# A change to a kernel

A Trainium2 kernel in Tile for eight cores. Each change is traced through the code before it is run; then its result is given, and at the end why.

## The inputs

From the reference program:

~~~python
kernel_name = 'mk_perceiver_d1_seqx_r2_f9faf3'
~~~

The reference program's inputs, by name, type and shape, before any split over the cores:

~~~text
x: bfloat16 [16, 64, 512]
ctx_1024: bfloat16 [16, 512, 512]
L0_xattn_Wq: bfloat16 [512, 1024]
L0_xattn_bq: bfloat16 [1024]
L0_xattn_Wk: bfloat16 [512, 1024]
L0_xattn_bk: bfloat16 [1024]
L0_xattn_Wv: bfloat16 [512, 1024]
L0_xattn_bv: bfloat16 [1024]
L0_xattn_Wo: bfloat16 [1024, 512]
L0_xattn_bo: bfloat16 [512]
L0_xattn_ln_gamma: bfloat16 [512]
L0_xattn_ln_beta: bfloat16 [512]
L0_attn_Wq: bfloat16 [512, 512]
L0_attn_bq: bfloat16 [512]
L0_attn_Wk: bfloat16 [512, 512]
L0_attn_bk: bfloat16 [512]
L0_attn_Wv: bfloat16 [512, 512]
L0_attn_bv: bfloat16 [512]
L0_attn_Wo: bfloat16 [512, 512]
L0_attn_bo: bfloat16 [512]
L0_ffn_W1: bfloat16 [8, 512, 2048]
L0_ffn_b1: bfloat16 [8, 2048]
L0_ffn_W2: bfloat16 [8, 2048, 512]
L0_ffn_b2: bfloat16 [8, 512]
L0_ffn_Wr: bfloat16 [512, 8]
L0_ffn_br: bfloat16 [8]
~~~

## The kernel

This version passes the check below. Parts that the changes do not touch are left out, as marked.

~~~python
import numpy as np
import concourse.bass as bass
import concourse.tile as tile
from concourse import mybir
from concourse.libnrt import (
    PhysicalAddress,
    get_dma_mask_from_physical,
    logical_to_physical_core_id,
)
BF = mybir.dt.bfloat16
F32 = mybir.dt.float32
I32 = mybir.dt.int32
ACT = mybir.ActivationFunctionType
ALU = mybir.AluOpType
AX = mybir.AxisListType
ALL = ("core_a", "core_b", "hbm")
BIG = 4096.0
def input_shard_spec():
    return {
        "x": (ALL, None, None),
        "ctx_1024": (ALL, None, None),
        "L0_ffn_W1": (("core_a", "core_b"), None, None),
        "L0_ffn_b1": (("core_a", "core_b"), None),
        "L0_ffn_W2": (("core_a", "core_b"), None, None),
        "L0_ffn_b2": (("core_a", "core_b"), None),
    }
def _consts():
    import ml_dtypes
    ident = np.eye(128)
    tri = np.triu(np.ones((128, 128)), 1)
    ones = np.ones((128, 128))
    iota = np.tile(np.arange(128)[None, :], (128, 1))
    cb = np.concatenate([ident, tri, ones, iota], axis=1).astype(ml_dtypes.bfloat16)
# ... lines 34 to 44 left out
    cf = np.concatenate(
        [np.tile(a, (4, 1)) for a in (cos * s, sin * s, cos, sin)], axis=1
    ).astype(np.float32)
    return cb, cf
def _route(arm, targets):
    first = arm.logical - arm.logical % 8
    node4 = arm.node_id_4 & 1
# ... lines 52 to 67 left out
def kernel(tc, ins, outs):
# ... lines 69 to 71 left out
    cb_d = nc.inline_tensor(cb_np, name="cb_table")
    cf_d = nc.inline_tensor(cf_np, name="cf_table")
    out = outs[0]
    ins = {k: v[tuple(slice(None) for _ in v.shape)] for k, v in ins.items()}
    out = out[tuple(slice(None) for _ in out.shape)]
    import contextlib
    with contextlib.ExitStack() as st:
        const = st.enter_context(tc.tile_pool(name="const", bufs=1))
        wpool = st.enter_context(tc.tile_pool(name="wpool", bufs=1))
        keep = st.enter_context(tc.tile_pool(name="keep", bufs=1))
        small = st.enter_context(tc.tile_pool(name="small", bufs=4))
        xallf = keep.tile([128, 4, 264], F32, name="xallf")
        xall = xallf[:, :, 0:256].bitcast(BF)
        prt = keep.tile([128, 4, 512], BF, name="prt")
        fin = keep.tile([128, 8, 512], BF, name="fin")
        nc.gpsimd.memset(fin[:], 0.0)
        cc = st.enter_context(
            tc.collective(replica_groups=groups, shared_outs=[xallf[:], prt[:], fin[:]], sems=3)
        )
        cb = const.tile([128, 512], BF, name="cb")
        cf = const.tile([128, 256], F32, name="cf")
        nc.scalar.dma_start(out=cb[:], in_=cb_d[:, :])
        ident, tri, ones, iota = (cb[:, i * 128 : (i + 1) * 128] for i in range(4))
        xin = keep.tile([128, 512], BF, name="xin")
        nc.sync.dma_start(out=xin[:], in_=ins["x"].rearrange("b s d -> (b s) d"))
        ctxn = wpool.tile([128, 8, 512], BF, name="ctxn")
        ctx_v = ins["ctx_1024"].rearrange("b (r p) d -> p (b r) d", p=128)
        wkq = wpool.tile([128, 2, 4, 1024], BF, name="wkq", tag="wkq")
        wk = wkq[:, 0, :, :]
        wq = wkq[:, 1, :, :]
        wk_v = ins["L0_xattn_Wk"].rearrange("(k p) n -> p k n", p=128)
        nc.sync.dma_start(out=ctxn[:, 0:4, :], in_=ctx_v[:, 0:4, :])
        nc.sync.dma_start(out=wk[:, :, 0:512], in_=wk_v[:, :, 0:512])
        brow = const.tile([128, 128], BF, name="brow")
        nc.gpsimd.memset(brow[:], 0.0)
        boff = 0
        bpos = {}
        for nm, rows in (
            ("L0_xattn_bq", 8),
# ... lines 111 to 113 left out
        ):
            nc.scalar.dma_start(
                out=brow[boff : boff + rows, :], in_=ins[nm].rearrange("(r f) -> r f", f=128)
            )
            bpos[nm] = boff
            boff += rows
        bpos["b1"] = boff
        nc.scalar.dma_start(
            out=brow[boff : boff + 32, :],
            in_=ins["L0_ffn_b1"].rearrange("e (r f) -> (e r) f", f=128),
        )
        nc.sync.dma_start(out=ctxn[:, 4:8, :], in_=ctx_v[:, 4:8, :])
        nc.sync.dma_start(out=wk[:, :, 512:1024], in_=wk_v[:, :, 512:1024])
        nc.sync.dma_start(out=wq, in_=ins["L0_xattn_Wq"].rearrange("(k p) n -> p k n", p=128))
        wv = wpool.tile([128, 4, 1024], BF, name="wv")
        nc.sync.dma_start(out=wv[:], in_=ins["L0_xattn_Wv"].rearrange("(k p) n -> p k n", p=128))
        wo = wpool.tile([128, 8, 512], BF, name="wo")
        nc.sync.dma_start(out=wo[:], in_=ins["L0_xattn_Wo"].rearrange("(k p) n -> p k n", p=128))
        def bcast(nm, ap):
            t = const.tile([128, 512], BF, name=nm)
            nc.scalar.dma_start(out=t[:], in_=ap.unsqueeze(0).to_broadcast([128, 512]))
            return t
        bo_b = bcast("bo_b", ins["L0_xattn_bo"])
        ga_b = bcast("ga_b", ins["L0_xattn_ln_gamma"])
        be_b = bcast("be_b", ins["L0_xattn_ln_beta"])
        abo_b = bcast("abo_b", ins["L0_attn_bo"])
        b2_b = [bcast(f"b2_b{e}", ins["L0_ffn_b2"][e, :]) for e in range(2)]
        nc.scalar.dma_start(out=cf[:], in_=cf_d[:, :])
        aw = {}
        for nm in ("Wq", "Wk", "Wv", "Wo"):
            t = wpool.tile([128, 4, 512], BF, name="a" + nm)
            nc.sync.dma_start(
                out=t[:], in_=ins["L0_attn_" + nm].rearrange("(k p) n -> p k n", p=128)
            )
            aw[nm] = t
        abr = const.tile([1, 2, 2, 512], BF, name="abr")
        nc.scalar.dma_start(out=abr[:, 0, 0, :], in_=ins["L0_attn_bq"].unsqueeze(0))
        nc.scalar.dma_start(out=abr[:, 1, 0, :], in_=ins["L0_attn_bk"].unsqueeze(0))
        wr = const.tile([128, 4, 8], BF, name="wr")
        nc.scalar.dma_start(out=wr[:], in_=ins["L0_ffn_Wr"].rearrange("(k p) n -> p k n", p=128))
        brr = const.tile([1, 8], BF, name="brr")
        nc.scalar.dma_start(out=brr[:], in_=ins["L0_ffn_br"].unsqueeze(0))
        w1 = []
        w2 = []
        def load_w1(e):
            t = wpool.tile([128, 4, 2048], BF, name=f"w1_{e}")
            w1.append(t)
            v = ins["L0_ffn_W1"][e, :, :].rearrange("(k p) n -> p k n", p=128)
            nc.sync.dma_start(out=t[:], in_=v)
        def load_w2(e, tag):
            t = wpool.tile([128, 16, 512], BF, name=f"w2_{e}", tag=tag)
            w2.append(t)
            v = ins["L0_ffn_W2"][e, :, :].rearrange("(k p) n -> p k n", p=128)
            nc.sync.dma_start(out=t[:], in_=v)
        load_w1(0)
        load_w2(0, "w2a")
        load_w1(1)
        asw = {}
        for i, nm in enumerate(("Wq", "Wk")):
            t = wpool.tile([128, 4, 512], BF, name="s" + nm)
            src = aw[nm][:].rearrange("p k (c two) -> p (k c) two", two=2)
            dst = t[:].rearrange("p k (c two) -> p (k c) two", two=2)
            nc.gpsimd.tensor_copy(out=dst[:, :, 0], in_=src[:, :, 1])
            nc.gpsimd.tensor_copy(out=dst[:, :, 1], in_=src[:, :, 0])
            asw[nm] = t
            src = abr[:, i, 0, :].rearrange("p (c two) -> p c two", two=2)
            dst = abr[:, i, 1, :].rearrange("p (c two) -> p c two", two=2)
            nc.gpsimd.tensor_copy(out=dst[:, :, 0], in_=src[:, :, 1])
            nc.gpsimd.tensor_copy(out=dst[:, :, 1], in_=src[:, :, 0])
        mhalf = const.tile([128, 1], F32, name="mhalf")
        nc.gpsimd.memset(mhalf[:], -0.5)
        def ln_stats(src):
            stt = small.tile([128, 6], F32, name="stt")
            nc.vector.bn_stats(out=stt[:], in_=src)
            mv = small.tile([128, 2], F32, name="mv")
            nc.vector.bn_aggr(out=mv[:], in_=stt[:])
            rstd = small.tile([128, 1], F32, name="rstd")
            nc.vector.tensor_scalar_add(out=rstd[:], in0=mv[:, 1:2], scalar1=1e-5)
            nc.gpsimd.tensor_tensor(out=rstd[:], in0=rstd[:], in1=mhalf[:], op=ALU.pow)
            return mv, rstd
        def normalize(dst, src, mv, rstd):
            nc.vector.tensor_scalar(
                out=dst, in0=src, scalar1=mv[:, 0:1], scalar2=rstd[:],
                op0=ALU.subtract, op1=ALU.mult,
            )
        x1 = keep.tile([128, 512], F32, name="x1")
        with (
            tc.tile_pool(name="xa", bufs=1) as xa,
            tc.tile_pool(name="xw", bufs=3) as xw,
            tc.tile_pool(name="pp", bufs=3, space=bass.MemoryType.PSUM) as pp,
            tc.tile_pool(name="pt", bufs=2, space=bass.MemoryType.PSUM) as ptp,
            tc.tile_pool(name="ps", bufs=2, space=bass.MemoryType.PSUM) as psp,
            tc.tile_pool(name="po", bufs=1, space=bass.MemoryType.PSUM) as pop,
        ):
            bt_ps = ptp.tile([128, 128], BF, name="bt_ps", tag="tr")
            nc.tensor.transpose(bt_ps[:], brow[:], ident)
            bt = const.tile([128, 128], F32, name="bt")
            nc.vector.tensor_copy(out=bt[:], in_=bt_ps[:])
            bq8 = const.tile([128, 8], F32, name="bq8")
            nc.vector.tensor_scalar_mul(bq8[:], bt[:, 0:8], 0.125)
            mv, rstd = ln_stats(xin[:])
            xn = xa.tile([128, 512], F32, name="xn")
            normalize(xn[:], xin[:], mv, rstd)
            xnb = xa.tile([128, 512], BF, name="xnb")
            nc.vector.tensor_copy(out=xnb[:], in_=xn[:])
            xnT = xa.tile([128, 4, 128], BF, name="xnT")
            tp = ptp.tile([128, 4, 128], BF, name="tp", tag="tr")
            for k in range(4):
                nc.tensor.transpose(tp[:, k, :], xnb[:, k * 128 : (k + 1) * 128], ident)
            nc.vector.tensor_scalar_mul(out=xnT[:], in0=tp[:], scalar1=0.125)
            ctxT = xa.tile([128, 4, 1024], BF, name="ctxT")
            for r in range(8):
                tp = ptp.tile([128, 4, 128], BF, name="tp", tag="tr")
                for k in range(4):
                    nc.tensor.transpose(tp[:, k, :], ctxn[:, r, k * 128 : (k + 1) * 128], ident)
                (nc.vector.tensor_copy if r % 2 else nc.scalar.copy)(
                    out=ctxT[:, :, r * 128 : (r + 1) * 128], in_=tp[:]
                )
            qbd = xa.tile([128, 8, 2, 128], BF, name="qbd")
            nc.gpsimd.memset(qbd[:], 0.0)
            for jj in range(2):
                qp = pp.tile([128, 4, 2, 64], F32, name="qp", tag="big")
# ... lines 236 to 244 left out
                for h in range(2):
                    pr = slice(64 * h, 64 * h + 64)
                    nc.vector.tensor_tensor(
                        out=qbd[pr, jj * 4 : jj * 4 + 4, :, 64 * h : 64 * h + 64],
                        in0=qp[pr, :, :, :],
                        in1=bq8[pr, jj * 4 : jj * 4 + 4].unsqueeze(2).unsqueeze(3).to_broadcast([64, 4, 2, 64]),
                        op=ALU.add,
                    )
            V = xa.tile([128, 8, 1024], BF, name="V")
            oT = xa.tile([128, 8, 128], BF, name="oT")
            ev = 0
            for b in range(2):
                for r in range(4):
                    rr = b * 4 + r
                    for hf in range(2):
                        vp = pp.tile([128, 512], F32, name="vp", tag="big")
                        for k in range(4):
                            nc.tensor.matmul(
                                vp[:],
                                lhsT=ctxT[:, k, rr * 128 : (rr + 1) * 128],
                                rhs=wv[:, k, hf * 512 : (hf + 1) * 512],
                                start=k == 0,
                                stop=k == 3,
                            )
                        (nc.vector.tensor_copy if ev % 2 else nc.scalar.copy)(
                            out=V[:, rr, hf * 512 : (hf + 1) * 512], in_=vp[:]
                        )
                        ev += 1
                for j in range(8):
                    kp = pp.tile([128, 512], F32, name="kp", tag="big")
                    for k in range(4):
                        nc.tensor.matmul(
                            kp[:],
                            lhsT=wk[:, k, j * 128 : (j + 1) * 128],
                            rhs=ctxT[:, k, b * 512 : (b + 1) * 512],
                            start=k == 0,
                            stop=k == 3,
                        )
                    kc = xw.tile([128, 512], BF, name="kc")
                    bkc = bt[:, bpos["L0_xattn_bk"] + j : bpos["L0_xattn_bk"] + j + 1]
                    if ev % 2:
                        nc.vector.tensor_scalar_add(out=kc[:], in0=kp[:], scalar1=bkc)
                    else:
                        nc.scalar.activation(out=kc[:], in_=kp[:], func=ACT.Identity, bias=bkc)
                    ev += 1
                    sp = psp.tile([128, 512], F32, name="sp", tag="s")
                    nc.tensor.matmul(sp[:], lhsT=qbd[:, j, b, :], rhs=kc[:], start=True, stop=True)
                    nmax = small.tile([128, 1], F32, name="nmax")
                    nc.vector.tensor_reduce(
                        out=nmax[:], in_=sp[:], axis=AX.X, op=ALU.max, negate=True
                    )
                    P = xw.tile([128, 512], BF, name="P")
                    rs = small.tile([128, 1], F32, name="rs")
                    nc.scalar.activation(
                        out=P[:], in_=sp[:], func=ACT.Exp, bias=nmax[:], accum_out=rs[:]
                    )
                    ri = small.tile([128, 1], F32, name="ri")
                    nc.vector.reciprocal(out=ri[:], in_=rs[:])
                    dg = xw.tile([128, 128], BF, name="dg")
                    nc.vector.tensor_scalar_mul(out=dg[:], in0=ident, scalar1=ri[:])
                    pt = psp.tile([128, 4, 128], F32, name="ptt", tag="s")
                    for kt in range(4):
                        nc.tensor.matmul(
                            pt[:, kt, :],
                            lhsT=P[:, kt * 128 : (kt + 1) * 128],
                            rhs=dg[:],
                            start=True,
                            stop=True,
                        )
                    PT = xw.tile([128, 4, 128], BF, name="PT")
                    (nc.vector.tensor_copy if ev % 2 else nc.scalar.copy)(out=PT[:], in_=pt[:])
                    op_ = pop.tile([128, 128], F32, name="op_", tag="o")
                    for kt in range(4):
                        nc.tensor.matmul(
                            op_[:],
                            lhsT=V[:, b * 4 + kt, j * 128 : (j + 1) * 128],
                            rhs=PT[:, kt, :],
                            start=kt == 0,
                            stop=kt == 3,
                        )
                    for h in range(2):
                        pr = slice(64 * h, 64 * h + 64)
                        c0 = bpos["L0_xattn_bv"] + j
                        nc.vector.tensor_scalar_add(
                            out=oT[pr, j, b * 64 : b * 64 + 64],
                            in0=op_[pr, 64 * h : 64 * h + 64],
                            scalar1=bt[pr, c0 : c0 + 1],
                        )
            yp = pp.tile([128, 512], F32, name="yp", tag="big")
            for j in range(8):
                nc.tensor.matmul(yp[:], lhsT=oT[:, j, :], rhs=wo[:, j, :], start=j == 0, stop=j == 7)
            res = xa.tile([128, 512], F32, name="res")
            nc.gpsimd.tensor_add(out=res[:], in0=xn[:], in1=bo_b[:])
            nc.vector.tensor_add(out=res[:], in0=res[:], in1=yp[:])
            mv, rstd = ln_stats(res[:])
            normalize(res[:], res[:], mv, rstd)
            xb = xa.tile([128, 512], F32, name="xb")
            nc.gpsimd.tensor_add(out=xb[:], in0=xin[:], in1=be_b[:])
            nc.vector.tensor_mul(out=res[:], in0=res[:], in1=ga_b[:])
            nc.vector.tensor_add(out=x1[:], in0=res[:], in1=xb[:])
        load_w2(1, "wkq")
        x2 = keep.tile([128, 512], F32, name="x2")
        with (
            tc.tile_pool(name="sa", bufs=1) as sa,
            tc.tile_pool(name="qps", bufs=4, space=bass.MemoryType.PSUM) as qps,
            tc.tile_pool(name="sps", bufs=1, space=bass.MemoryType.PSUM) as sps,
            tc.tile_pool(name="tps", bufs=2, space=bass.MemoryType.PSUM) as tps,
        ):
            mv, rstd = ln_stats(x1[:])
            xnb = sa.tile([128, 512], BF, name="xnb2")
            normalize(xnb[:], x1[:], mv, rstd)
            nc.gpsimd.tensor_add(out=x1[:], in0=x1[:], in1=abo_b[:])
            xnT = sa.tile([128, 4, 192], BF, name="xnT2")
            tp = tps.tile([128, 4, 128], BF, name="tp2", tag="t")
# ... lines 359 to 362 left out
            qb2 = sa.tile([128, 4, 4, 128], BF, name="qb2")
            nc.gpsimd.memset(qb2[:], 0.0)
            k2 = sa.tile([128, 4, 128], BF, name="k2")
            for i, nm in enumerate(("Wq", "Wk")):
                pss = []
                for sw, W in ((0, aw[nm]), (1, asw[nm])):
                    ps = qps.tile([128, 4, 128], F32, name="qk_ps", tag="q")
                    for j in range(4):
# ... lines 371 to 378 left out
                        nc.tensor.matmul(
                            ps[:, j, :],
                            lhsT=abr[:, i, sw, j * 128 : (j + 1) * 128],
                            rhs=ones[0:1, :],
                            start=False,
                            stop=True,
# ... lines 385 to 387 left out
                for sw in range(2):
                    t = sa.tile([128, 4, 2, 64], BF, name=f"rt{i}{sw}")
# ... lines 390 to 411 left out
            vbd = sa.tile([128, 2, 8, 64], BF, name="vbd")
            nc.gpsimd.memset(vbd[:], 0.0)
            for sw in range(2):
                vp = qps.tile([128, 512], F32, name="v2p", tag="q")
# ... lines 416 to 429 left out
            S = sps.tile([128, 16, 64], F32, name="S2")
# ... lines 431 to 439 left out
            mx = small.tile([128, 16], F32, name="mx")
            P2f = sa.tile([128, 16, 64], F32, name="P2f")
            P2 = sa.tile([128, 16, 64], BF, name="P2")
            sm = small.tile([128, 16], F32, name="sm")
# ... lines 444 to 461 left out
            pt2 = sa.tile([128, 8, 128], BF, name="pt2")
            for g in range(2):
                tp = tps.tile([128, 4, 128], BF, name="tp3", tag="t")
# ... lines 465 to 473 left out
            cps = qps.tile([128, 4, 128], F32, name="cps", tag="q")
# ... lines 475 to 483 left out
            cT = sa.tile([128, 4, 128], BF, name="cT")
# ... lines 485 to 491 left out
            yp = qps.tile([128, 512], F32, name="yp2", tag="q")
            for j in range(4):
                nc.tensor.matmul(
                    yp[:], lhsT=cT[:, j, :], rhs=aw["Wo"][:, j, :], start=j == 0, stop=j == 3
                )
            nc.vector.tensor_add(out=x2[:], in0=yp[:], in1=x1[:])
            mv, rstd = ln_stats(x2[:])
            x3 = sa.tile([128, 512], F32, name="x3")
            normalize(x3[:], x2[:], mv, rstd)
            xsf = keep.tile([128, 264], F32, name="xsf")
            xs = xsf[:, 0:256].bitcast(BF)
            nc.scalar.copy(out=xs, in_=x3[:])
            xl = sa.tile([128, 512], BF, name="xl")
            nc.vector.tensor_sub(out=xl[:], in0=x3[:], in1=xs)
            xrT = sa.tile([128, 2, 4, 128], BF, name="xrT")
            for i, src in enumerate((xs, xl[:])):
                tp = tps.tile([128, 4, 128], BF, name="tp4", tag="t")
# ... lines 509 to 511 left out
            lp = qps.tile([128, 8], F32, name="lp", tag="q")
# ... lines 513 to 519 left out
            lg = small.tile([128, 8], F32, name="lg")
            nc.vector.tensor_copy(out=lg[:], in_=lp[:])
            t8 = small.tile([128, 8], F32, name="t8")
            nc.vector.max(out=t8[:], in_=lg[:])
            nm = small.tile([128, 1], F32, name="nm")
            nc.vector.tensor_scalar_mul(nm[:], t8[:, 0:1], -1.0)
            ex = small.tile([128, 8], F32, name="ex")
            nc.scalar.activation(out=ex[:], in_=lg[:], func=ACT.Exp, bias=nm[:])
            we = small.tile([128, 8], F32, name="we")
            wsum = small.tile([128, 1], F32, name="wsum")
# ... lines 530 to 533 left out
            wrc = small.tile([128, 1], F32, name="wrc")
# ... lines 535 to 538 left out
        late = st.enter_context(tc.tile_pool(name="late", bufs=1))
# ... lines 540 to 552 left out
        cc.wait_inc(cc.sems[0], 16, acquire=[xallf[:]])
        ps_ = late.tile([128, 4, 512], BF, name="ps_")
        with (
            tc.tile_pool(name="fm", bufs=1) as fm,
            tc.tile_pool(name="fw", bufs=2) as fw,
            tc.tile_pool(name="acc", bufs=1, space=bass.MemoryType.PSUM) as accp,
            tc.tile_pool(name="gp", bufs=1, space=bass.MemoryType.PSUM) as gp,
            tc.tile_pool(name="hp", bufs=2, space=bass.MemoryType.PSUM) as hpp,
            tc.tile_pool(name="yp", bufs=1, space=bass.MemoryType.PSUM) as ypp,
        ):
            pid = nc.vector.partition_id()
            wv_all = xallf[:, :, 256:264]
            wown = fm.tile([128, 2, 4], F32, name="wown")
# ... lines 566 to 569 left out
            m = fm.tile([128, 2, 5], BF, name="m")
            nc.vector.memset(m[:], 0.0)
            nc.vector.tensor_single_scalar(out=m[:, :, 0:4], in_=wown[:], scalar=0.0, op=ALU.is_gt)
            cum = fm.tile([128, 2, 5], BF, name="cum")
# ... lines 574 to 576 left out
            pp_ = gp.tile([128, 2, 5], F32, name="pp_", tag="g")
# ... lines 578 to 581 left out
            mb = fm.tile([128, 2, 4], F32, name="mb")
# ... lines 583 to 585 left out
            pos = fm.tile([128, 2, 4], F32, name="pos")
            nc.vector.tensor_tensor(out=pos[:], in0=pp_[:, :, 0:4], in1=mb[:], op=ALU.add)
            cnt = fm.tile([128, 2], I32, name="cnt")
# ... lines 589 to 603 left out
            acc = [accp.tile([128, 512], F32, name=f"acc{s}") for s in range(4)]
            def ffn_tile(e, t, first):
                if t:
                    pst = fw.tile([128, 4], F32, name="pst")
# ... lines 608 to 610 left out
                P = fw.tile([128, 4, 128], BF, name="Pg")
                Pw = fw.tile([128, 4, 128], BF, name="Pw")
# ... lines 613 to 621 left out
                g = gp.tile([128, 4, 128], F32, name="gx", tag="g")
# ... lines 623 to 628 left out
                xsel = fw.tile([128, 4, 128], BF, name="xsel")
                nc.vector.tensor_copy(out=xsel[:], in_=g[:])
                hT = fw.tile([128, 16, 128], BF, name="hT")
                for q in range(4):
                    hp_ = hpp.tile([128, 4, 128], F32, name="hp_")
# ... lines 634 to 644 left out
                ct_ps = gp.tile([128, 4, 128], BF, name="ct_ps", tag="g")
                for s in range(4):
                    nc.tensor.transpose(ct_ps[:, s, :], Pw[:, s, :], ident)
                ct = fw.tile([128, 4, 128], BF, name="ct")
                nc.vector.tensor_copy(out=ct[:], in_=ct_ps[:])
                y = ypp.tile([128, 512], F32, name="y")
# ... lines 651 to 654 left out
                yb = fw.tile([128, 512], BF, name="yb")
                nc.vector.tensor_add(out=yb[:], in0=y[:], in1=b2_b[e][:])
# ... lines 657 to 685 left out
        cc.wait_inc(cc.sems[1], 16, acquire=[prt[:]])
        fo = late.tile([128, 512], BF, name="fo")
        t0 = late.tile([128, 512], F32, name="t0")
        t1 = late.tile([128, 512], F32, name="t1")
# ... lines 690 to 693 left out
        for arm in tc.SwitchCoreId([mybir.EngineType.Pool]):
# ... lines 695 to 709 left out
            if me == 0:
                cc.wait_inc(cc.sems[2], 64, acquire=[fin[:]])
        nc.sync.dma_start(
            out=out.rearrange("(r b) s d -> (b s) r d", b=2), in_=fin[:]
        )
~~~

## The check

Each version is built for the chip and then run in the instruction-level simulator with its race detector on. The run must end, and the outputs must be finite and agree with the reference within bounds. A version can fail by a data race, a semaphore race, a deadlock, NaN or inf, wrong values, a read of memory that it has not written, or a refusal by the build. The simulator fills memory that was never written with NaN and refuses most reads of bytes that still belong to an earlier tile. Tile gives a tile its slot at its first write; tiles of one tag take their slots in the order in which the code first writes them, while other ready work may be reordered; a deadlock over slots is found when the kernel is built.

## Change 1, to the kernel above

~~~diff
--- before.py
+++ after.py
@@ -84,26 +84,30 @@
         xall = xallf[:, :, 0:256].bitcast(BF)
         prt = keep.tile([128, 4, 512], BF, name="prt")
         fin = keep.tile([128, 8, 512], BF, name="fin")
-        nc.gpsimd.memset(fin[:], 0.0)
         cc = st.enter_context(
             tc.collective(replica_groups=groups, shared_outs=[xallf[:], prt[:], fin[:]], sems=3)
         )
         cb = const.tile([128, 512], BF, name="cb")
         cf = const.tile([128, 256], F32, name="cf")
-        nc.scalar.dma_start(out=cb[:], in_=cb_d[:, :])
         ident, tri, ones, iota = (cb[:, i * 128 : (i + 1) * 128] for i in range(4))
         xin = keep.tile([128, 512], BF, name="xin")
-        nc.sync.dma_start(out=xin[:], in_=ins["x"].rearrange("b s d -> (b s) d"))
         ctxn = wpool.tile([128, 8, 512], BF, name="ctxn")
         ctx_v = ins["ctx_1024"].rearrange("b (r p) d -> p (b r) d", p=128)
         wkq = wpool.tile([128, 2, 4, 1024], BF, name="wkq", tag="wkq")
         wk = wkq[:, 0, :, :]
         wq = wkq[:, 1, :, :]
         wk_v = ins["L0_xattn_Wk"].rearrange("(k p) n -> p k n", p=128)
+        wq_v = ins["L0_xattn_Wq"].rearrange("(k p) n -> p k n", p=128)
+        nc.sync.dma_start(out=cb[:], in_=cb_d[:, :])
         nc.sync.dma_start(out=ctxn[:, 0:4, :], in_=ctx_v[:, 0:4, :])
+        nc.sync.dma_start(out=xin[:], in_=ins["x"].rearrange("b s d -> (b s) d"))
         nc.sync.dma_start(out=wk[:, :, 0:512], in_=wk_v[:, :, 0:512])
+        nc.sync.dma_start(out=wq[:, :, 0:512], in_=wq_v[:, :, 0:512])
+        nc.sync.dma_start(out=wk[:, :, 512:1024], in_=wk_v[:, :, 512:1024])
+        nc.sync.dma_start(out=wq[:, :, 512:1024], in_=wq_v[:, :, 512:1024])
+        nc.sync.dma_start(out=ctxn[:, 4:8, :], in_=ctx_v[:, 4:8, :])
         brow = const.tile([128, 128], BF, name="brow")
-        nc.gpsimd.memset(brow[:], 0.0)
+        nc.vector.memset(brow[:], 0.0)
         boff = 0
         bpos = {}
         for nm, rows in (
@@ -112,33 +116,34 @@
             ("L0_xattn_bv", 8),
             ("L0_attn_bv", 4),
         ):
-            nc.scalar.dma_start(
+            nc.gpsimd.dma_start(
                 out=brow[boff : boff + rows, :], in_=ins[nm].rearrange("(r f) -> r f", f=128)
             )
             bpos[nm] = boff
             boff += rows
         bpos["b1"] = boff
-        nc.scalar.dma_start(
+        nc.gpsimd.dma_start(
             out=brow[boff : boff + 32, :],
             in_=ins["L0_ffn_b1"].rearrange("e (r f) -> (e r) f", f=128),
         )
-        nc.sync.dma_start(out=ctxn[:, 4:8, :], in_=ctx_v[:, 4:8, :])
-        nc.sync.dma_start(out=wk[:, :, 512:1024], in_=wk_v[:, :, 512:1024])
-        nc.sync.dma_start(out=wq, in_=ins["L0_xattn_Wq"].rearrange("(k p) n -> p k n", p=128))
-        wv = wpool.tile([128, 4, 1024], BF, name="wv")
-        nc.sync.dma_start(out=wv[:], in_=ins["L0_xattn_Wv"].rearrange("(k p) n -> p k n", p=128))
-        wo = wpool.tile([128, 8, 512], BF, name="wo")
-        nc.sync.dma_start(out=wo[:], in_=ins["L0_xattn_Wo"].rearrange("(k p) n -> p k n", p=128))
-        def bcast(nm, ap):
-            t = const.tile([128, 512], BF, name=nm)
-            nc.scalar.dma_start(out=t[:], in_=ap.unsqueeze(0).to_broadcast([128, 512]))
-            return t
-        bo_b = bcast("bo_b", ins["L0_xattn_bo"])
-        ga_b = bcast("ga_b", ins["L0_xattn_ln_gamma"])
-        be_b = bcast("be_b", ins["L0_xattn_ln_beta"])
-        abo_b = bcast("abo_b", ins["L0_attn_bo"])
-        b2_b = [bcast(f"b2_b{e}", ins["L0_ffn_b2"][e, :]) for e in range(2)]
-        nc.scalar.dma_start(out=cf[:], in_=cf_d[:, :])
+        mhalf = const.tile([128, 1], F32, name="mhalf")
+        nc.vector.memset(mhalf[:], -0.5)
+        warm = const.tile([128, 1], F32, name="warm")
+        nc.scalar.activation(out=warm[:], in_=mhalf[:], func=ACT.Exp)
+        qbd = keep.tile([128, 8, 2, 128], BF, name="qbd")
+        nc.gpsimd.memset(qbd[:], 0.0)
+        nc.gpsimd.memset(fin[:], 0.0)
+        wvo = wpool.tile([128, 8192], BF, name="wvo", tag="wvo")
+        wv = wvo[:, 0:4096].rearrange("p (k n) -> p k n", k=4)
+        wo = wvo[:, 4096:8192].rearrange("p (k n) -> p k n", k=8)
+        nc.sync.dma_start(out=wv, in_=ins["L0_xattn_Wv"].rearrange("(k p) n -> p k n", p=128))
+        nc.sync.dma_start(out=wo, in_=ins["L0_xattn_Wo"].rearrange("(k p) n -> p k n", p=128))
+        rowb = const.tile([1, 6, 512], BF, name="rowb")
+        for i, nm in enumerate(("L0_xattn_bo", "L0_attn_bo", "L0_attn_bq", "L0_attn_bk")):
+            nc.gpsimd.dma_start(out=rowb[:, i, :], in_=ins[nm].unsqueeze(0))
+        gb = const.tile([128, 2, 512], BF, name="gb")
+        for i, nm in enumerate(("L0_xattn_ln_gamma", "L0_xattn_ln_beta")):
+            nc.gpsimd.dma_start(out=gb[:, i, :], in_=ins[nm].unsqueeze(0).to_broadcast([128, 512]))
         aw = {}
         for nm in ("Wq", "Wk", "Wv", "Wo"):
             t = wpool.tile([128, 4, 512], BF, name="a" + nm)
@@ -146,17 +151,20 @@
                 out=t[:], in_=ins["L0_attn_" + nm].rearrange("(k p) n -> p k n", p=128)
             )
             aw[nm] = t
-        abr = const.tile([1, 2, 2, 512], BF, name="abr")
-        nc.scalar.dma_start(out=abr[:, 0, 0, :], in_=ins["L0_attn_bq"].unsqueeze(0))
-        nc.scalar.dma_start(out=abr[:, 1, 0, :], in_=ins["L0_attn_bk"].unsqueeze(0))
+        nc.sync.dma_start(out=cf[:], in_=cf_d[:, :])
         wr = const.tile([128, 4, 8], BF, name="wr")
-        nc.scalar.dma_start(out=wr[:], in_=ins["L0_ffn_Wr"].rearrange("(k p) n -> p k n", p=128))
+        nc.gpsimd.dma_start(out=wr[:], in_=ins["L0_ffn_Wr"].rearrange("(k p) n -> p k n", p=128))
         brr = const.tile([1, 8], BF, name="brr")
-        nc.scalar.dma_start(out=brr[:], in_=ins["L0_ffn_br"].unsqueeze(0))
+        nc.gpsimd.dma_start(out=brr[:], in_=ins["L0_ffn_br"].unsqueeze(0))
+        b2_b = const.tile([128, 2, 512], BF, name="b2_b")
+        nc.sync.dma_start(
+            out=b2_b[:].rearrange("p e d -> p (e d)"),
+            in_=ins["L0_ffn_b2"].rearrange("e d -> (e d)").unsqueeze(0).to_broadcast([128, 1024]),
+        )
         w1 = []
         w2 = []
-        def load_w1(e):
-            t = wpool.tile([128, 4, 2048], BF, name=f"w1_{e}")
+        def load_w1(e, tag):
+            t = wpool.tile([128, 4, 2048], BF, name=f"w1_{e}", tag=tag)
             w1.append(t)
             v = ins["L0_ffn_W1"][e, :, :].rearrange("(k p) n -> p k n", p=128)
             nc.sync.dma_start(out=t[:], in_=v)
@@ -165,9 +173,8 @@
             w2.append(t)
             v = ins["L0_ffn_W2"][e, :, :].rearrange("(k p) n -> p k n", p=128)
             nc.sync.dma_start(out=t[:], in_=v)
-        load_w1(0)
+        load_w1(0, "w1a")
         load_w2(0, "w2a")
-        load_w1(1)
         asw = {}
         for i, nm in enumerate(("Wq", "Wk")):
             t = wpool.tile([128, 4, 512], BF, name="s" + nm)
@@ -176,17 +183,16 @@
             nc.gpsimd.tensor_copy(out=dst[:, :, 0], in_=src[:, :, 1])
             nc.gpsimd.tensor_copy(out=dst[:, :, 1], in_=src[:, :, 0])
             asw[nm] = t
-            src = abr[:, i, 0, :].rearrange("p (c two) -> p c two", two=2)
-            dst = abr[:, i, 1, :].rearrange("p (c two) -> p c two", two=2)
+            src = rowb[:, 2 + i, :].rearrange("p (c two) -> p c two", two=2)
+            dst = rowb[:, 4 + i, :].rearrange("p (c two) -> p c two", two=2)
             nc.gpsimd.tensor_copy(out=dst[:, :, 0], in_=src[:, :, 1])
             nc.gpsimd.tensor_copy(out=dst[:, :, 1], in_=src[:, :, 0])
-        mhalf = const.tile([128, 1], F32, name="mhalf")
-        nc.gpsimd.memset(mhalf[:], -0.5)
-        def ln_stats(src):
-            stt = small.tile([128, 6], F32, name="stt")
-            nc.vector.bn_stats(out=stt[:], in_=src)
+        def ln_stats(chunks):
+            stt = small.tile([128, 2, 6], F32, name="stt")
+            for i, c in enumerate(chunks):
+                nc.vector.bn_stats(out=stt[:, i, :], in_=c)
             mv = small.tile([128, 2], F32, name="mv")
-            nc.vector.bn_aggr(out=mv[:], in_=stt[:])
+            nc.vector.bn_aggr(out=mv[:], in_=stt[:, 0 : len(chunks), :])
             rstd = small.tile([128, 1], F32, name="rstd")
             nc.vector.tensor_scalar_add(out=rstd[:], in0=mv[:, 1:2], scalar1=1e-5)
             nc.gpsimd.tensor_tensor(out=rstd[:], in0=rstd[:], in1=mhalf[:], op=ALU.pow)
@@ -199,39 +205,38 @@
         x1 = keep.tile([128, 512], F32, name="x1")
         with (
             tc.tile_pool(name="xa", bufs=1) as xa,
-            tc.tile_pool(name="xw", bufs=3) as xw,
+            tc.tile_pool(name="xw", bufs=4) as xw,
             tc.tile_pool(name="pp", bufs=3, space=bass.MemoryType.PSUM) as pp,
             tc.tile_pool(name="pt", bufs=2, space=bass.MemoryType.PSUM) as ptp,
-            tc.tile_pool(name="ps", bufs=2, space=bass.MemoryType.PSUM) as psp,
-            tc.tile_pool(name="po", bufs=1, space=bass.MemoryType.PSUM) as pop,
+            tc.tile_pool(name="ps", bufs=3, space=bass.MemoryType.PSUM) as psp,
         ):
+            ctxT = xa.tile([128, 4, 1024], BF, name="ctxT")
+            def ctx_transpose(r):
+                tp = ptp.tile([128, 4, 128], BF, name="tp", tag="tr")
+                for k in range(4):
+                    nc.tensor.transpose(tp[:, k, :], ctxn[:, r, k * 128 : (k + 1) * 128], ident)
+                (nc.vector.tensor_copy if r < 4 else nc.scalar.copy)(
+                    out=ctxT[:, :, r * 128 : (r + 1) * 128], in_=tp[:]
+                )
+            for r in range(4):
+                ctx_transpose(r)
+            mv, rstd = ln_stats([xin[:]])
+            xn = xa.tile([128, 512], F32, name="xn")
+            normalize(xn[:], xin[:], mv, rstd)
+            xnb = xa.tile([128, 512], BF, name="xnb")
+            nc.scalar.copy(out=xnb[:], in_=xn[:])
             bt_ps = ptp.tile([128, 128], BF, name="bt_ps", tag="tr")
             nc.tensor.transpose(bt_ps[:], brow[:], ident)
             bt = const.tile([128, 128], F32, name="bt")
             nc.vector.tensor_copy(out=bt[:], in_=bt_ps[:])
             bq8 = const.tile([128, 8], F32, name="bq8")
             nc.vector.tensor_scalar_mul(bq8[:], bt[:, 0:8], 0.125)
-            mv, rstd = ln_stats(xin[:])
-            xn = xa.tile([128, 512], F32, name="xn")
-            normalize(xn[:], xin[:], mv, rstd)
-            xnb = xa.tile([128, 512], BF, name="xnb")
-            nc.vector.tensor_copy(out=xnb[:], in_=xn[:])
             xnT = xa.tile([128, 4, 128], BF, name="xnT")
             tp = ptp.tile([128, 4, 128], BF, name="tp", tag="tr")
             for k in range(4):
                 nc.tensor.transpose(tp[:, k, :], xnb[:, k * 128 : (k + 1) * 128], ident)
             nc.vector.tensor_scalar_mul(out=xnT[:], in0=tp[:], scalar1=0.125)
-            ctxT = xa.tile([128, 4, 1024], BF, name="ctxT")
-            for r in range(8):
-                tp = ptp.tile([128, 4, 128], BF, name="tp", tag="tr")
-                for k in range(4):
-                    nc.tensor.transpose(tp[:, k, :], ctxn[:, r, k * 128 : (k + 1) * 128], ident)
-                (nc.vector.tensor_copy if r % 2 else nc.scalar.copy)(
-                    out=ctxT[:, :, r * 128 : (r + 1) * 128], in_=tp[:]
-                )
-            qbd = xa.tile([128, 8, 2, 128], BF, name="qbd")
-            nc.gpsimd.memset(qbd[:], 0.0)
-            for jj in range(2):
+            def q_proj(jj):
                 qp = pp.tile([128, 4, 2, 64], F32, name="qp", tag="big")
                 for j in range(4):
                     for k in range(4):
@@ -250,98 +255,122 @@
                         in1=bq8[pr, jj * 4 : jj * 4 + 4].unsqueeze(2).unsqueeze(3).to_broadcast([64, 4, 2, 64]),
                         op=ALU.add,
                     )
-            V = xa.tile([128, 8, 1024], BF, name="V")
+            PT = xa.tile([128, 2, 4, 1024], BF, name="PT")
+            pcT = xa.tile([128, 4, 8, 2, 2, 64], BF, name="pcT")
+            kcs = {}
+            Ps = {}
+            def k_proj(i):
+                b, j = divmod(i, 8)
+                kp = pp.tile([128, 512], F32, name="kp", tag="big")
+                for k in range(4):
+                    nc.tensor.matmul(
+                        kp[:],
+                        lhsT=wk[:, k, j * 128 : (j + 1) * 128],
+                        rhs=ctxT[:, k, b * 512 : (b + 1) * 512],
+                        start=k == 0,
+                        stop=k == 3,
+                    )
+                kc = xw.tile([128, 512], BF, name="kc")
+                c0 = bpos["L0_xattn_bk"] + j
+                nc.scalar.activation(
+                    out=kc[:], in_=kp[:], func=ACT.Identity, bias=bt[:, c0 : c0 + 1]
+                )
+                kcs[i] = kc
+            def scores(i):
+                b, j = divmod(i, 8)
+                sp = psp.tile([128, 512], F32, name="sp", tag="s")
+                nc.tensor.matmul(sp[:], lhsT=qbd[:, j, b, :], rhs=kcs.pop(i)[:], start=True, stop=True)
+                nmax = small.tile([128, 1], F32, name="nmax")
+                nc.vector.tensor_reduce(
+                    out=nmax[:], in_=sp[:], axis=AX.X, op=ALU.max, negate=True
+                )
+                P = xw.tile([128, 512], BF, name="P")
+                rs = small.tile([128, 1], F32, name="rs")
+                nc.scalar.activation(
+                    out=P[:], in_=sp[:], func=ACT.Exp, bias=nmax[:], accum_out=rs[:]
+                )
+                ri = small.tile([128, 1], F32, name="ri")
+                nc.vector.reciprocal(out=ri[:], in_=rs[:])
+                nc.vector.tensor_scalar_mul(out=P[:], in0=P[:], scalar1=ri[:])
+                Ps[i] = P
+            def p_transpose(i):
+                b, j = divmod(i, 8)
+                P = Ps.pop(i)
+                pt = ptp.tile([128, 4, 128], BF, name="ptt", tag="tr")
+                for kt in range(4):
+                    nc.tensor.transpose(pt[:, kt, :], P[:, kt * 128 : (kt + 1) * 128], ident)
+                nc.vector.tensor_copy(out=PT[:, b, :, j * 128 : (j + 1) * 128], in_=pt[:])
+            def p_ctx(b, hf, c):
+                pc = pp.tile([128, 512], F32, name="pc", tag="big")
+                for kt in range(4):
+                    nc.tensor.matmul(
+                        pc[:],
+                        lhsT=ctxn[:, b * 4 + kt, c * 128 : (c + 1) * 128],
+                        rhs=PT[:, b, kt, hf * 512 : (hf + 1) * 512],
+                        start=kt == 0,
+                        stop=kt == 3,
+                    )
+                (nc.vector.tensor_copy if c % 2 else nc.scalar.copy)(
+                    out=pcT[:, c, 4 * hf : 4 * hf + 4, :, b, :],
+                    in_=pc[:].rearrange("p (j h q) -> p j h q", j=4, h=2),
+                )
+            for i in range(20):
+                if i < 16:
+                    k_proj(i)
+                if i in (0, 3):
+                    q_proj(i // 3)
+                if 1 <= i < 5:
+                    ctx_transpose(3 + i)
+                if 1 <= i < 17:
+                    scores(i - 1)
+                if 3 <= i < 19:
+                    p_transpose(i - 3)
+                if i >= 16:
+                    for hf in range(2):
+                        p_ctx(0, hf, i - 16)
+            for hf in range(2):
+                for c in range(4):
+                    p_ctx(1, hf, c)
             oT = xa.tile([128, 8, 128], BF, name="oT")
-            ev = 0
-            for b in range(2):
-                for r in range(4):
-                    rr = b * 4 + r
-                    for hf in range(2):
-                        vp = pp.tile([128, 512], F32, name="vp", tag="big")
-                        for k in range(4):
+            c0 = bpos["L0_xattn_bv"]
+            for jj in range(2):
+                op_ = pp.tile([128, 4, 128], F32, name="op_", tag="big")
+                for j in range(4):
+                    for c in range(4):
+                        for h in range(2):
+                            n0 = (4 * jj + j) * 128 + 64 * h
                             nc.tensor.matmul(
-                                vp[:],
-                                lhsT=ctxT[:, k, rr * 128 : (rr + 1) * 128],
-                                rhs=wv[:, k, hf * 512 : (hf + 1) * 512],
-                                start=k == 0,
-                                stop=k == 3,
+                                op_[64 * h : 64 * h + 64, j, :],
+                                lhsT=wv[:, c, n0 : n0 + 64],
+                                rhs=pcT[:, c, 4 * jj + j, h, :, :],
+                                start=c == 0,
+                                stop=c == 3,
                             )
-                        (nc.vector.tensor_copy if ev % 2 else nc.scalar.copy)(
-                            out=V[:, rr, hf * 512 : (hf + 1) * 512], in_=vp[:]
-                        )
-                        ev += 1
+                nc.vector.tensor_tensor(
+                    out=oT[:, 4 * jj : 4 * jj + 4, :],
+                    in0=op_[:],
+                    in1=bt[:, c0 + 4 * jj : c0 + 4 * jj + 4].unsqueeze(2).to_broadcast([128, 4, 128]),
+                    op=ALU.add,
+                )
+            xb = xa.tile([128, 512], F32, name="xb")
+            nc.gpsimd.tensor_add(out=xb[:], in0=xin[:], in1=gb[:, 1, :])
+            res = xa.tile([128, 512], F32, name="res")
+            yp = pp.tile([128, 512], F32, name="yp", tag="big")
+            for hf in range(2):
+                cs = slice(256 * hf, 256 * hf + 256)
+                nc.tensor.matmul(yp[:, cs], lhsT=ones[0:1, :], rhs=rowb[:, 0, cs], start=True, stop=False)
                 for j in range(8):
-                    kp = pp.tile([128, 512], F32, name="kp", tag="big")
-                    for k in range(4):
-                        nc.tensor.matmul(
-                            kp[:],
-                            lhsT=wk[:, k, j * 128 : (j + 1) * 128],
-                            rhs=ctxT[:, k, b * 512 : (b + 1) * 512],
-                            start=k == 0,
-                            stop=k == 3,
-                        )
-                    kc = xw.tile([128, 512], BF, name="kc")
-                    bkc = bt[:, bpos["L0_xattn_bk"] + j : bpos["L0_xattn_bk"] + j + 1]
-                    if ev % 2:
-                        nc.vector.tensor_scalar_add(out=kc[:], in0=kp[:], scalar1=bkc)
-                    else:
-                        nc.scalar.activation(out=kc[:], in_=kp[:], func=ACT.Identity, bias=bkc)
-                    ev += 1
-                    sp = psp.tile([128, 512], F32, name="sp", tag="s")
-                    nc.tensor.matmul(sp[:], lhsT=qbd[:, j, b, :], rhs=kc[:], start=True, stop=True)
-                    nmax = small.tile([128, 1], F32, name="nmax")
-                    nc.vector.tensor_reduce(
-                        out=nmax[:], in_=sp[:], axis=AX.X, op=ALU.max, negate=True
-                    )
-                    P = xw.tile([128, 512], BF, name="P")
-                    rs = small.tile([128, 1], F32, name="rs")
-                    nc.scalar.activation(
-                        out=P[:], in_=sp[:], func=ACT.Exp, bias=nmax[:], accum_out=rs[:]
-                    )
-                    ri = small.tile([128, 1], F32, name="ri")
-                    nc.vector.reciprocal(out=ri[:], in_=rs[:])
-                    dg = xw.tile([128, 128], BF, name="dg")
-                    nc.vector.tensor_scalar_mul(out=dg[:], in0=ident, scalar1=ri[:])
-                    pt = psp.tile([128, 4, 128], F32, name="ptt", tag="s")
-                    for kt in range(4):
-                        nc.tensor.matmul(
-                            pt[:, kt, :],
-                            lhsT=P[:, kt * 128 : (kt + 1) * 128],
-                            rhs=dg[:],
-                            start=True,
-                            stop=True,
-                        )
-                    PT = xw.tile([128, 4, 128], BF, name="PT")
-                    (nc.vector.tensor_copy if ev % 2 else nc.scalar.copy)(out=PT[:], in_=pt[:])
-                    op_ = pop.tile([128, 128], F32, name="op_", tag="o")
-                    for kt in range(4):
-                        nc.tensor.matmul(
-                            op_[:],
-                            lhsT=V[:, b * 4 + kt, j * 128 : (j + 1) * 128],
-                            rhs=PT[:, kt, :],
-                            start=kt == 0,
-                            stop=kt == 3,
-                        )
-                    for h in range(2):
-                        pr = slice(64 * h, 64 * h + 64)
-                        c0 = bpos["L0_xattn_bv"] + j
-                        nc.vector.tensor_scalar_add(
-                            out=oT[pr, j, b * 64 : b * 64 + 64],
-                            in0=op_[pr, 64 * h : 64 * h + 64],
-                            scalar1=bt[pr, c0 : c0 + 1],
-                        )
-            yp = pp.tile([128, 512], F32, name="yp", tag="big")
-            for j in range(8):
-                nc.tensor.matmul(yp[:], lhsT=oT[:, j, :], rhs=wo[:, j, :], start=j == 0, stop=j == 7)
-            res = xa.tile([128, 512], F32, name="res")
-            nc.gpsimd.tensor_add(out=res[:], in0=xn[:], in1=bo_b[:])
-            nc.vector.tensor_add(out=res[:], in0=res[:], in1=yp[:])
-            mv, rstd = ln_stats(res[:])
-            normalize(res[:], res[:], mv, rstd)
-            xb = xa.tile([128, 512], F32, name="xb")
-            nc.gpsimd.tensor_add(out=xb[:], in0=xin[:], in1=be_b[:])
-            nc.vector.tensor_mul(out=res[:], in0=res[:], in1=ga_b[:])
-            nc.vector.tensor_add(out=x1[:], in0=res[:], in1=xb[:])
+                    nc.tensor.matmul(yp[:, cs], lhsT=oT[:, j, :], rhs=wo[:, j, cs], start=False, stop=j == 7)
+                nc.vector.tensor_add(out=res[:, cs], in0=xn[:, cs], in1=yp[:, cs])
+            mv, rstd = ln_stats([res[:, 0:256], res[:, 256:512]])
+            nc.vector.scalar_tensor_tensor(
+                out=res[:], in0=res[:], scalar=mv[:, 0:1], in1=gb[:, 0, :],
+                op0=ALU.subtract, op1=ALU.mult,
+            )
+            nc.vector.scalar_tensor_tensor(
+                out=x1[:], in0=res[:], scalar=rstd[:], in1=xb[:], op0=ALU.mult, op1=ALU.add
+            )
+        load_w1(1, "wvo")
         load_w2(1, "wkq")
         x2 = keep.tile([128, 512], F32, name="x2")
         with (
@@ -350,10 +379,9 @@
             tc.tile_pool(name="sps", bufs=1, space=bass.MemoryType.PSUM) as sps,
             tc.tile_pool(name="tps", bufs=2, space=bass.MemoryType.PSUM) as tps,
         ):
-            mv, rstd = ln_stats(x1[:])
+            mv, rstd = ln_stats([x1[:]])
             xnb = sa.tile([128, 512], BF, name="xnb2")
             normalize(xnb[:], x1[:], mv, rstd)
-            nc.gpsimd.tensor_add(out=x1[:], in0=x1[:], in1=abo_b[:])
             xnT = sa.tile([128, 4, 192], BF, name="xnT2")
             tp = tps.tile([128, 4, 128], BF, name="tp2", tag="t")
             for k in range(4):
@@ -378,7 +406,7 @@
                             )
                         nc.tensor.matmul(
                             ps[:, j, :],
-                            lhsT=abr[:, i, sw, j * 128 : (j + 1) * 128],
+                            lhsT=rowb[:, 2 + i + 2 * sw, j * 128 : (j + 1) * 128],
                             rhs=ones[0:1, :],
                             start=False,
                             stop=True,
@@ -490,12 +518,13 @@
                 op=ALU.add,
             )
             yp = qps.tile([128, 512], F32, name="yp2", tag="q")
+            nc.tensor.matmul(yp[:], lhsT=ones[0:1, :], rhs=rowb[:, 1, :], start=True, stop=False)
             for j in range(4):
                 nc.tensor.matmul(
-                    yp[:], lhsT=cT[:, j, :], rhs=aw["Wo"][:, j, :], start=j == 0, stop=j == 3
+                    yp[:], lhsT=cT[:, j, :], rhs=aw["Wo"][:, j, :], start=False, stop=j == 3
                 )
             nc.vector.tensor_add(out=x2[:], in0=yp[:], in1=x1[:])
-            mv, rstd = ln_stats(x2[:])
+            mv, rstd = ln_stats([x2[:]])
             x3 = sa.tile([128, 512], F32, name="x3")
             normalize(x3[:], x2[:], mv, rstd)
             xsf = keep.tile([128, 264], F32, name="xsf")
@@ -653,7 +682,7 @@
                         y[:], lhsT=hT[:, ht, :], rhs=w2[e][:, ht, :], start=ht == 0, stop=ht == 15
                     )
                 yb = fw.tile([128, 512], BF, name="yb")
-                nc.vector.tensor_add(out=yb[:], in0=y[:], in1=b2_b[e][:])
+                nc.vector.tensor_add(out=yb[:], in0=y[:], in1=b2_b[:, e, :])
                 for s in range(4):
                     nc.tensor.matmul(
                         acc[s][:], lhsT=ct[:, s, :], rhs=yb[:], start=first, stop=True,
~~~

### Trace

**1. The diff, in order.**
- `memset(fin)` moves from before `tc.collective(... shared_outs=[xallf[:], prt[:], fin[:]] ...)` to after it, still on gpsimd.
- Loads are reordered: `cb`, `xin`, halves of `wk` and `wq`, and `ctxn`. The `brow` memset moves to vector and its row loads to gpsimd.
- `mhalf` moves to vector, an Exp `warm` is added, and `qbd` moves to `keep`.
- `wv` and `wo` become views of `wvo`, whose tag `w1_1` takes later.
- `rowb`, `gb` and one `b2_b` replace the broadcast tiles and `abr`.
- `ln_stats` takes chunks.
- PSUM in the first phase: `pp` 3, `pt` 2, `ps` 3; `po` is gone.
- Cross attention becomes a pipeline over `i`. `V` is replaced by `PT` and `pcT`.
- `yp` is done in two halves, and the first LN tail is fused.
- In the second phase, `abo` enters through a K=1 matmul into `yp2`.

**2. Banks and bytes.** The PSUM total is 3+2+3 = 8 banks, which fits. `V` (16 KiB) gives way to `PT`, 2·4·1024·2 = 16 KiB, plus `pcT`, 4·8·2·2·64·2 = 16 KiB. `w1_1` no longer has its own 16 KiB. `xw` goes from 3·3.25 KiB to 4·2 KiB. The constants removed are six broadcast tiles and `abr`, 6+4 KiB; those added are 6+2+2 KiB. Net growth is about nil, so space closes.

**3. `wvo` and `wkq` slots.** Does `load_w1(1, "wvo")` deadlock? Its tile is 4·2048·2 = 16 KiB and `wvo` is 8192·2, the same. The last reads of `wvo` are the `wo[:, j, cs]` matmuls, written before the load, and none of them needs `w1_1`. The list order stays `w1_0`, `w1_1`. Closed.

**4. The pipeline by hand.**
- i=0: `k_proj(0)` reads `ctxT[:, k, 0:512]`, filled by the four transposes before it; `q_proj(0)` fills `qbd` for j 0..3.
- i=1..4: `ctx_transpose(4..7)`, before `k_proj(8)` reads columns 512:1024.
- i=3: `q_proj(1)`; j=4 is first scored at i=5.
- i=8: `scores(7)` and `p_transpose(5)`. The live `P` tiles are 5, 6 and 7, three of four slots.
- i=16: `scores(15)`, `p_transpose(13)`, `p_ctx(0, hf, 0)`; `PT[:, 0]` was complete at i=10.
- i=18 does `p_transpose(15)`; `p_ctx(1, ...)` comes after the loop.

`kcs` holds at most two of four `kc` slots. No wait cycle appears.

**5. Does (P·ctx)·Wv equal P·(ctx·Wv)?** `P` is scaled by `ri` before the transpose, so rows sum to one up to rounding and adding `bv` at the end is right. `pc` columns are (j, h, q), the same split as the `rearrange` into `pcT[:, c, 4*hf:4*hf+4, :, b, :]`. The read `pcT[:, c, 4*jj+j, h, :, :]` is 2·64 columns in (b, q) order, which is the old `oT` layout. Values agree.

**6. Accumulation in `op_`.** For j=0 the order is c=0 h=0 start, c=0 h=1 start, then c=1 for both. Does the second start clear the first group's bits? The Trainium skill's PSUM page limits the clear to the bank times the written quadrants. h=0 writes quadrants 0 and 1, h=1 quadrants 2 and 3. The next j starts after the previous one has stopped, and a clear leaves data in place. The two are column tiles, which may share a bank on disjoint partitions. Closed.

**7. `yp` halves.** The start at `hf=1` clears the whole bank's bits, but half 0 has stopped. Vector reads half 0 from the bank PE writes next; Tile serializes same-bank pairs of two engines within one tensor. Closed.

**8. Transpose and LN operands.** `ptt` is BF, like `P`, as a transpose output must be. `bn_stats` over two 256 chunks writes `stt[:, 0:2]`, and `bn_aggr` reads just those; one-chunk callers read `stt[:, 0:1]`. The fused tail is (res − mean)·gamma, then times `rstd` plus `xin + beta`, as before.

**9. `rowb`.** Rows 0..3 are loaded as bo, attn bo, bq and bk; 4 and 5 are the swaps. Index `2 + i + 2*sw` gives 2, 4, 3, 5, all written. `yp2` gains row 1 where `x1` lost `abo_b`; `x1` is otherwise only in the sum with `yp2` among printed lines. `b2_b[:, e, :]` is loaded flat over 1024. Closed.

**10. `fin` and the peers.** `fin` is in `shared_outs`, so peer cores write it; the local wait is `cc.wait_inc(cc.sems[2], 64, acquire=[fin[:]])` under `if me == 0`. The other cores need the memset because they also store `fin`. Previously the memset preceded the `tc.collective` line, so whatever tells peers that the shared buffers are ready came after it. Now it follows. What else puts core 0's memset before a peer's write into its `fin`?

**11. A causal chain.** On core 0, a later gpsimd op, `pow`, completes after the memset in Tile's tick count, vector waits on it, and `xsf` follows. Its receivers wait on `sems[0]`, so peers that get core 0's `xsf` are ordered behind the memset. But `xallf` and `prt` have four slots while `fin` has eight, and the FFN weights are sharded over `core_a` and `core_b` only, with `x` over all three axes. That points to exchanges within groups of four and a final gather over eight. A core of the other four would have no message from core 0 in its past except the ready signal. The routes are in omitted lines, so this is inferred.

**12. The consequence.** If the ready signal belongs to collective entry, a write to `fin` from the other group is unordered with core 0's memset, on two engines and two cores. In time they are far apart, but a race detector needs an order. `acquire=[fin[:]]` orders the later local read only; it does not place the memset before the remote write.

**13. Weighing.** The arithmetic, slots, banks and pipeline close. The one open place is the memset moved past the collective: no printed line orders it before remote writes into `fin` from the other half. The forecast is a data race on `fin`. The main alternative is a pass, if readiness is signalled later or the omitted routes supply the chain.

Verdict before the run: it fails with a data race (chance of passing: 42 in 100).

### Result

The version failed with a data race.

~~~text
concourse.bass_interp.WorkerRaceCondition: Worker process crashed during simulation: 1 (exit code 1)
Worker 1 raised bass_rust.RaceCondition: Multi-core race on fin_108: prior op issued by core 0, current op issued by core 1 (detected on core 0)
WRITE(fin_108) without proper synchronization with prior op WRITE(fin_108) which is core 0 Pool instruction #11, but this WRITE is only synchronized with core 0 Pool instructions through #4.
Prior Instruction I-138 :  PL Memset wait:S[DMAHOSTGEN0_88]>=16 out=[dt.bfloat16@fin_108_set:[[4096, 128], [1, 4096]]] mode=Const constant=0  layer=timed_kernel
Current Instruction I-3456 :  PL RemoteDMAHostgenTriggerAnt wait:S[monotonic_255]>=R[Pool_monotonic_255_cnt] out=[dt.bfloat16@fin_108_set+512:[[4096, 128], [1, 512]]] in=[dt.bfloat16@fo_3442_set:[[512, 128], [1, 512]]] local_sem_update=SyncUpdate(sync_type='semaphore', id=132, ant_name='DMAHOSTGEN3_88', update_mode='sem-add-imm', update_value=8, update_reg=None) dma_engine_masks=[255] alu_ops=[0] n_srcs=[1] n_dsts=[1] dst_core_ids=[4] dst_routing_ids=[0] dst_write_sems=[103] dst_write_sem_names=['collective_2_88'] src_core_ids=[256] src_read_sems=[256] src_read_sem_names=['']  layer=timed_kern [cut]
Prior Instruction Traceback:
File "kernel.py", line 135, in kernel
nc.gpsimd.memset(fin[:], 0.0)
Current Instruction Traceback:
File "kernel.py", line 730, in kernel
cc.remote_dma_fused(
~~~

## Trying a fix

Steps 10 to 13 of the trace found this fault: core 0's Pool instruction #11, the `nc.gpsimd.memset(fin[:], 0.0)` that now follows `tc.collective`, is unordered with core 1's write to `fin_108`, which is synchronized with core 0's Pool only through #4. The repair returns the memset above the collective.

~~~diff
--- before.py
+++ after.py
@@ -85,4 +85,5 @@
         prt = keep.tile([128, 4, 512], BF, name="prt")
         fin = keep.tile([128, 8, 512], BF, name="fin")
+        nc.gpsimd.memset(fin[:], 0.0)
         cc = st.enter_context(
             tc.collective(replica_groups=groups, shared_outs=[xallf[:], prt[:], fin[:]], sems=3)
@@ -133,5 +134,4 @@
         qbd = keep.tile([128, 8, 2, 128], BF, name="qbd")
         nc.gpsimd.memset(qbd[:], 0.0)
-        nc.gpsimd.memset(fin[:], 0.0)
         wvo = wpool.tile([128, 8192], BF, name="wvo", tag="wvo")
         wv = wvo[:, 0:4096].rearrange("p (k n) -> p k n", k=4)
~~~

With the memset written before `tc.collective`, as in the passing version, it again precedes the point up to which peers are ordered behind core 0's Pool queue. No tile or byte total changes, and `qbd` keeps its own memset. The remaining risk is a second fault that the race stopped the run from reaching, in the new pipeline, the reused `wvo` slot or the `op_` groups; the trace closed those by hand, so a pass is likely. Chance of passing: 85 in 100.

The patched version passed the check.

The pass confirms that the memset above `tc.collective` restores the missing order; the run was not on a chip. The patch cures the fault and gives up only the later place of the `fin` memset in the Pool queue, behind the row loads and the `qbd` memset. The rest of the change stays. No other printed memset touches a buffer in `shared_outs`. The pass does not show which entry instruction carries the order.

## Why change 1 failed

The rule comes from the message and the code: an initialisation of a buffer that peers write must be ordered before their writes. Standing above the line that offers the buffer to them is one way; a later chain of waits from the initialisation to each peer's write would be another. Before the change, the zeroing stood above `tc.collective`.

On a chip only the checker objects, as far as the printed text shows: the memset is early Pool work on core 0, and core 1's send of `fo` follows the whole FFN and the exchanges.

The trace in hindsight. The forecast was right. Step 10 decided it, by asking what puts the memset before a peer's write now that it follows `tc.collective`.

One wording is false. Step 9 says `x1` "is otherwise only in the sum with `yp2`"; `ln_stats([x1[:]])` and `normalize(xnb[:], x1[:], mv, rstd)` read it too. Both stand before the place of the removed `abo_b` add, so the step's conclusion holds.

Steps 11 and 12 rested on left-out routes and a guess. The writer is core 1, and the message does not show whether core 1 belongs to an "other four". The result settles step 12's doubt: no chain orders the memset before that write.

The recounts in steps 2 to 4 hold (8 banks, 16 KiB each for `PT` and `pcT`, three live `P` tiles), and the patched version keeps all of that code.

To carry over. When a change moves the initialisation of a buffer listed in `shared_outs`, check that it still stands before the `tc.collective` line, or that every peer's write is ordered behind it by some other chain. A later `wait_inc` with that buffer in `acquire=` does not order the initialisation before the peers' writes.
